# A change to a kernel

A Trainium2 kernel in raw Bass. Each change is traced through the code before it is run; then its result is given, and at the end why.

## The inputs

From the reference program:

~~~python
kernel_name = 'mk_recurrent_d2_jaxref_r4_14fd29'
~~~

The reference program's inputs, by name, type and shape:

~~~text
L0_attn_x: float32 [2, 2048, 256]
L0_attn_Wq: float32 [256, 256]
L0_attn_bq: float32 [256]
L0_attn_Wk: float32 [256, 256]
L0_attn_bk: float32 [256]
L0_attn_Wv: float32 [256, 256]
L0_attn_bv: float32 [256]
L0_attn_Wo: float32 [256, 256]
L0_attn_bo: float32 [256]
L0_attn_layerscale: float32 [256]
L0_ffn_router_weight: float32 [16, 256]
L0_ffn_e_bias: float32 [16]
L0_ffn_gate_w: float32 [16, 128, 256]
L0_ffn_up_w: float32 [16, 128, 256]
L0_ffn_down_w: float32 [16, 256, 128]
L0_ffn_sh_gate_w: float32 [256, 256]
L0_ffn_sh_up_w: float32 [256, 256]
L0_ffn_sh_down_w: float32 [256, 256]
L1_attn_k: float32 [2048, 256]
L1_attn_v: float32 [2048, 256]
L1_ffn_W1: float32 [1024, 256]
L1_ffn_b1: float32 [1024]
L1_ffn_W2: float32 [256, 1024]
L1_ffn_b2: float32 [256]
~~~

## The kernel

This version passes the check below. Parts that the changes do not touch are left out, as marked.

~~~python
from contextlib import ExitStack
import math
import concourse.bass as bass
from concourse import mybir
P = 128
D = 256
KC = D // P
B, S = 2, 2048
T = B * S
TT = T // P
G4 = 4
NCH = TT // G4
CW = G4 * P
# ... lines 14 to 23 left out
NB = 2048
# ... lines 25 to 39 left out
K_S = 1024.0
GRAM_S = 64.0
# ... lines 42 to 46 left out
def build(nc, a, out):
    with ExitStack() as ctx:
# ... lines 49 to 79 left out
        xT = [f16(reg_x, h * 4096, 4096).rearrange("p (k t) -> p k t", k=KC) for h in range(2)]
# ... lines 81 to 95 left out
        gram = [sb(f"gram{h}", [P, KC, D], F16) for h in range(2)]
# ... lines 97 to 135 left out
        att = reg_w[:, 0:1024].rearrange("p (r c) -> p r c", c=CW)
        ah = f16(reg_w, 1024, 1024).rearrange("p (r c) -> p r c", c=CW)
        al = f16(reg_w, 2048, 1024).rearrange("p (r c) -> p r c", c=CW)
# ... lines 139 to 145 left out
        sx_sg = kb1[:, 0:2048].bitcast(F32).rearrange("p (r c) -> p r c", c=CW)
        cross_h = kb1[:, 2048:4096].rearrange("p (b t e) -> p b t e", b=4, e=E)
        sx_t1 = reg_v[:, 0:1024].rearrange("p (r c) -> p r c", c=CW)
        sx_hh = reg_v[:, 1024:2048].rearrange("p (r c) -> p r c", c=CW)
        sx_hT = [f16(reg_v, 2048 + h * 1024, 1024).rearrange("p (r e c) -> p r e c", r=2, c=CW) for h in range(2)]
# ... lines 151 to 189 left out
        sums = ctx.enter_context(nc.psum_tensor("sums", [P, 4 * 512], F32))
        bank = ([ctx.enter_context(nc.psum_tensor(f"bank{i}", [P, 512], F32)) for i in range(4)] +
                [sums[:, i * 512:(i + 1) * 512] for i in range(4)])
        s_bank, a_bank = bank[:4], bank[4:]
# ... lines 194 to 204 left out
        KN = NB // P // 2
        kn = [[f16(reg_x, h * 4096 + k * 2048, 1024).rearrange("p (n d) -> p n d", d=D) for k in range(KC)]
# ... lines 207 to 221 left out
        def first_step(c):
            return isinstance(c, int) and c == 0
# ... lines 224 to 260 left out
        gram_mm, gram_hi, gram_lo = sem("gram_mm"), sem("gram_hi"), sem("gram_lo")
        tn_step, tn_sum, tn_dma, tn_made = sem("tn_step"), sem("tn_sum"), sem("tn_dma"), sem("tn_made")
        jobs = []
        def job(need, blocks, hi, lo, scale):
            jobs.append((need, blocks, hi, lo, scale))
        def blk(x3, t, k):
            return x3[:, t, k * P:(k + 1) * P]
        for n, w in enumerate((st_wq, st_wk)):
# ... lines 269 to 287 left out
        EX_AT = {4 + 2 * n: n for n in range(EX_JOBS)}
# ... lines 289 to 295 left out
        late_k = [[kbT[h][:, q * KN + 4 * n:q * KN + 4 * n + 4, :, :].rearrange("p n k c -> p (n k) c")
                   for n in range(2)] for h in (1, 0) for q in range(KC)]
        late = [to for c in range(S // CW) for to in [late_w[c]] + late_k[c]]
# ... lines 299 to 301 left out
        LATE_AT = {S // P * c + LATE_STEPS[n]: LATE_PER * c + n for c in range(S // CW) for n in range(LATE_PER)}
# ... lines 303 to 306 left out
        def w_bank(n):
            return a_bank[n % 3]
# ... lines 309 to 319 left out
        pj = {n: sem(f"pj_{n}") for n in ("mm", "mv", "ve", "rs", "nmr", "qkn", "vhi", "vlo", "tr", "qhi", "qlo")}
# ... lines 321 to 349 left out
        vb_hi, vb_lo = sem("vb_hi"), sem("vb_lo")
# ... lines 351 to 354 left out
        class Mix:
            def __init__(self, nch, nt, stat, mov, pass1, second, pass2, func, scale, bias, split):
                self.nch, self.nt = nch, nt
                self.side = bias is not None
# ... lines 359 to 373 left out
            def s_ps(self, j):
                if not self.side:
# ... lines 376 to 385 left out
        THREE = ((0, 0), (1, 0), (0, 1))
        at_mix = [Mix(S // CW, S // P,
                      lambda part, k, j: qkT[part][:, KC + k, j * P:(j + 1) * P],
                      lambda part, k, c: qkT[part][:, k, bass.ds(c * CW, CW)],
                      THREE, lambda part, j: vp[part][:, j, :], THREE,
                      ACT.Sigmoid, 1.0 / (X_S * X_S * math.sqrt(D)), lambda j: nlogs[:, 0:1], ATT_S)
                  for b in range(B)]
        ff_mix = Mix(NCH, FF // P,
                     lambda part, k, j: w1T[:, j, k, :],
                     lambda part, k, c: xT[part][:, k, bass.ds(c * CW, CW)],
                     ((0, 0), (0, 1)), lambda part, j: w2T[:, j, :], ((0, 0), (1, 0)),
                     ACT.Gelu, 1.0 / X_S, lambda j: b1c[:, j:j + 1], GE_S)
        bk_mix = Mix(NCH, NB // P,
                     lambda part, k, j: kbT[part][:, j, k, :],
                     lambda part, k, c: qsT[part][:, k, bass.ds(c * CW, CW)],
                     THREE, lambda part, j: vb[part][:, j, :], THREE,
                     ACT.Gelu, 1.0 / (QS_S * K_S), None, GE_S)
        bk_b2, bk_tanh, bk_silu = sem("bk_b2"), sem("bk_tanh"), sem("bk_silu")
        block = ctx.enter_context(nc.Block())
        end_x = [(ln["lo"], at(2 * NCH - 1)), (w_lo, WP_SLOT)]
        end_ex = [(ex["lo"], at(EX_JOBS - 1)), (ex["hi"], at(EX_JOBS - 1))]
        end_pj = [[(pj[n], at((b + 1) * (S // P) - 1)) for n in ("qlo", "vlo")] for b in range(B)]
        end_sc = [(q, 16 * TT) for q in xr_st]
        end_sh = [(shx["ev"], at(SX - 1)), (shx["lo"], at(SX - 1)), (rt_done, 1), (w_lo, W_SLOTS)]
        end_rt = [(rt_done, 2)]
        end_mo = [(rex["ev"], at(NSLOT_T // 2 - 1))] + [(q, 16 * (NSLOT_T // 4) + 16) for q in rex_st]
        end_late = [(tn_made, 2), (kn_step, 3 * KC)]
        VB_N = NB // P // NCH
# ... lines 414 to 419 stand in the diff
        @block.sync
        def _(sp):
            def load(dst, src, name, **how):
                sp.dma_start(dst, src, **how).then_inc(ld[name], 16)
            for q in shx_st + rex_st + cb_st + [q for m in mx_st for q in m]:
                sp.sem_inc(q, 16)
            def load_x_all(c):
                sp.dma_start(x_all[:, c, :, :], x_c[c]).then_inc(x_ld[c], 16)
            load_x_all(0)
            load_x_all(1)
            load(st_rw, a["L0_ffn_router_weight"], "rw")
            load_x_all(2)
            load(st_wq, rows(a["L0_attn_Wq"]), "qk")
            load(st_wk, rows(a["L0_attn_Wk"]), "qk")
            load(st_wo, rows(a["L0_attn_Wo"]), "o_v")
            load(st_wv, rows(a["L0_attn_Wv"]), "o_v")
            load(bvf[:, :], a["L0_attn_bv"].rearrange("(t p) -> p t", p=P), "vb", allow_slow_non_contiguous=True)
            load_x_all(3)
# ... lines 438 to 449 left out
            for n, name in enumerate(("L0_attn_bq", "L0_attn_bk")):
# ... lines 451 to 473 left out
            def load_xr(c, i, g, more):
                if not first_step(g):
# ... lines 476 to 502 left out
            def late_piece(n):
                if n < 8:
                    load(st_k[:, 2 * n:2 * n + 2, :], rows(a["L1_attn_k"])[:, 2 * n:2 * n + 2, :], "bank")
                elif n < 12:
                    r = slice(2 * (n - 8), 2 * (n - 8) + 2)
# ... lines 508 to 587 left out
            final = store_mix(bk_mix, out_c, 0, lambda i: fbuf[i])
            def out_halves(c, i):
                for h in range(2):
                    sp.wait_ge(bk_mix.evac_done, at(bk_mix.ch(c)) + h)
                    sp.dma_start(out_c[c][:, 2 * h:2 * h + 2, :], fbuf[i][:, 2 * h:2 * h + 2, :]
                                 ).then_inc(bk_mix.stored[i], 16)
# ... lines 594 to 601 left out
            sp.wait_ge(bk_mix.stored[0], bk_mix.st(NCH // 2))
            sp.wait_ge(bk_mix.stored[1], bk_mix.st(NCH // 2) + 16)
        @block.gpsimd
        def _(pool):
# ... lines 606 to 635 left out
            def bias_row(b):
                pool.wait_ge(rt_mm, NCH)
                pool.wait_ge(shx["gu"], at(SX // B * (b + 1) - 1))
                for h in range(2):
                    pool.memset(xT[h][0:1, 0, b * S:(b + 1) * S], 0.0 if h else X_S).then_inc(ones_row, 1)
# ... lines 641 to 666 left out
            def second_round():
                gate(pool, end_mix(at_mix[0]))
                pool.wait_ge(ld["bank"], 16 * 8)
                for k in range(KC):
                    src = st_k[:, k * KN:(k + 1) * KN, :]
                    pool.tensor_scalar(kn[0][k], src, K_S, None, ALU.mult).then_inc(kn_step, 1)
                    pool.wait_ge(kn_step, 3 * k + 1)
                    pool.tensor_scalar(src, src, K_S, None, ALU.mult).then_inc(kn_step, 1)
                    pool.wait_ge(kn_step, 3 * k + 2)
                    pool.tensor_tensor(kn[1][k], src, kn[0][k], ALU.subtract).then_inc(kn_step, 1)
# ... lines 677 to 696 left out
            for b in range(B):
# ... lines 698 to 701 left out
                def qk_rows(c, i, g, more):
# ... lines 703 to 714 left out
                    elif b == 1 and c < YR * TOPK:
# ... lines 716 to 749 left out
        def _(pe):
# ... lines 751 to 754 left out
            def turn_weights(s):
# ... lines 756 to 761 left out
                elif s < WP_SLOT:
                    need, blocks = jobs[s - 1][0:2]
# ... lines 764 to 767 left out
                    for n, b in enumerate(blocks):
                        mm = pe.transpose(w_bank(s)[:, n * P:(n + 1) * P], b, ident[:, :])
                else:
                    pe.wait_ge(w_lo, WO_SLOT + 1)
                    pe.wait_ge(nat_lo, 1)
                    for k in range(KC):
                        for n, (m, (x, y)) in enumerate([(m, p) for m in range(KC) for p in THREE]):
# ... lines 775 to 785 left out
            def route(c):
                pe.wait_ge(ln["lo"], at(2 * c + 1))
                pe.wait_ge(w_lo, RW + 1)
                for m in range(G4):
                    for n, (k, (x, y)) in enumerate([(k, p) for k in range(KC) for p in THREE]):
                        mm = pe.matmul(a_bank[3][:, bass.ds((c * G4 + m) * E, E)],
                                       xT[x][:, k, bass.ds(c * CW + m * P, P)], rwT[y][:, k, :],
# ... lines 793 to 804 left out
            def counts():
                pe.wait_ge(rt_sel, 1)
                pe.wait_ge(w_lo, W_SLOTS)
                for k in range(4):
                    mm = pe.matmul(a_bank[3][:, k:k + 1], sel_h[:, k * P:(k + 1) * P], ones_h[:, 0:1],
                                   start=True, stop=True)
                mm.then_inc(rt_cnt, 1)
                pe.matmul(a_bank[2][:, :], before_h[:, :], sel_h[:, :], start=True, stop=False)
            def counts_ahead():
                pe.wait_ge(rt_col, 1)
                pe.wait_ge(cross_made, 4)
                for k in range(4):
                    pe.matmul(a_bank[3][:, E:2 * E], cnt_cols[:, k, :], same_eh[:, :], start=(k == 0), stop=(k == 3))
                for k in range(4):
                    mm = pe.matmul(a_bank[2][:, :], cnt_cols[:, k, :],
                                   cross_h[:, k, :, :].rearrange("p t e -> p (t e)"), start=False, stop=(k == 3))
                mm.then_inc(rt_cnt, 1)
            def project(b, t, i):
# ... lines 823 to 826 left out
                for n, (k, (x, y)) in enumerate([(k, p) for k in range(KC) for p in THREE]):
                    mm = pe.matmul(s_bank[i % 4][:, :], xT[x][:, k, bass.ds(b * S + t * P, P)], wqkT[y][:, k, :],
                                   start=(n == 0), stop=(n == 5))
                pe.wait_ge(pj["vlo"], at(first_t + t - 2))
                v_ps = a_bank[2 + i % 2][:, 0:D]
                for n, (k, (x, y)) in enumerate([(k, p) for k in range(KC) for p in THREE]):
                    mm = pe.matmul(v_ps, xT[x][:, k, bass.ds(b * S + t * P, P)], wpT[y][:, k, :],
# ... lines 834 to 842 left out
            def shared_expert():
                def gate_up(c, e):
                    pe.wait_ge(shx["h"], at(2 * c + e - 2))
                    for half in range(2):
                        for n, (kc, (x, y)) in enumerate([(kc, q) for kc in range(KC) for q in THREE]):
                            mm = pe.matmul(s_bank[2 * e + half][:, :], gu[x][:, E + e, kc, half * IM:(half + 1) * IM],
                                           xT[y][:, kc, c * CW:(c + 1) * CW], start=(n == 0), stop=(n == 5))
                    mm.then_inc(shx["gu"], 1)
                def down(c):
                    pe.wait_ge(shx["lo"], at(2 * c + 1))
                    for h in range(2):
                        pe.wait_ge(shx["ev"], at(2 * (c - 1) + h))
                        for q in (2 * h, 2 * h + 1):
                            for n, (e, (x, y)) in enumerate([(e, q2) for e in range(2) for q2 in THREE]):
                                mm = pe.matmul(a_bank[h][:, (q % 2) * D:(q % 2 + 1) * D],
# ... lines 858 to 884 left out
            def routed_experts():
# ... lines 886 to 892 left out
                def gate_up(c, i, es):
                    pe.wait_ge(rex["xl"], at(c))
                    pe.wait_ge(rex["h"], at(c - 2))
                    for m in range(2):
                        for n, (kc, (x, y)) in enumerate([(kc, q) for kc in range(KC) for q in THREE]):
# ... lines 898 to 901 left out
                def down(c, i, es):
                    pe.wait_ge(rex["lo"], at(c))
                    pe.wait_ge(rex["ev"], at(c - 2))
                    for m in range(2):
                        for n, (x, y) in enumerate(THREE):
                            mm = pe.matmul(a_bank[i][:, m * D:(m + 1) * D], ex_buf[3][x][:, i, m * P:(m + 1) * P],
# ... lines 908 to 929 left out
            def split_expert(k):
                if k in EX_AT:
                    need, blocks, _ = ex_job(EX_AT[k])
                    pe.wait_ge(ld[need], 32)
                    pe.wait_ge(ex["lo"], at(EX_AT[k] - 1))
                    for n, w in enumerate(blocks):
                        mm = pe.transpose(bank[3][:, n * P:(n + 1) * P], w, ident[:, :])
                    mm.then_inc(ex["turned"], 1)
            def beside_first(k):
                split_expert(k)
                if k == S // CW * (S // P) - 2:
                    pe.wait_ge(mx_act, at(at_mix[0].step(S // CW - 1, S // P - 2)))
# ... lines 942 to 952 left out
            def first(m, c, j, tile_ready=None, chunk_ready=None, cols=None):
                k = m.step(c, j)
                s_ps, back = m.s_ps(j)
                if first_step(c) and tile_ready:
                    tile_ready(j)
                if chunk_ready and j == 0:
                    chunk_ready(c)
                pe.wait_ge(m.act_done, at(k - back))
                seq = [(kc, q) for kc in range(KC) for q in m.pass1]
                for n, (kc, (x, y)) in enumerate(seq):
                    mm = pe.matmul(s_ps[:, :], m.stat(x, kc, j), m.mov(y, kc, c if cols is None else cols),
                                   start=(n == 0), stop=(n == len(seq) - 1))
                mm.then_inc(m.first_done, 1)
            def attention_loop(m, tile_ready, rows_ready, beside):
                def second(c, j):
                    k = m.step(c, j)
                    pe.wait_ge(m.lo_done, at(k))
                    rows_ready(j)
                    if j == 0:
                        pe.wait_ge(m.evac_read, at(m.ch(c - 2)))
                    for q in range(G4):
                        for n, (x, y) in enumerate(m.pass2):
                            mm = pe.matmul(sums[:, bass.ds((c & 1) * (2 * 512) + q * D, D)],
# ... lines 976 to 978 left out
                                           skip_group_check=True)
                    mm.then_inc(m.second_done, 1)
                with pe.Fori(0, m.nch) as c:
                    for j in range(m.nt):
                        if j + 2 < m.nt:
                            tile_ready(j + 2)
                            first(m, c, j + 2)
                        else:
                            with pe.If_lt(pe.to_reg(c), m.nch - 1):
                                first(m, c + 1, j + 2 - m.nt, cols=(c + 1) & (m.nch - 1))
                        second(c, j)
                        beside(c, j)
            def mix(m, at_step=None, tile_ready=None, rows_ready=None, chunk_ready=None, sums_free=None, side=None,
                    head=2, ahead=None):
                def second(c, i, j):
                    k = m.step(c, j)
                    pe.wait_ge(m.lo_done, at(k))
                    if first_step(c) and rows_ready:
                        rows_ready(j)
                    if j == 0:
                        pe.wait_ge(m.evac_read, at(m.ch(c - 2)))
                        if sums_free:
                            sums_free(c)
                    for q in range(G4):
                        for n, (x, y) in enumerate(m.pass2):
                            part = (ah, al)[x]
                            mm = pe.matmul(a_bank[2 * i + q // 2][:, (q % 2) * D:(q % 2 + 1) * D],
                                           part[:, j % 4, q * P:(q + 1) * P], m.second(y, j),
                                           start=(j == 0 and n == 0 and q % 2 == 0),
                                           stop=(j == m.nt - 1 and n == len(m.pass2) - 1 and q % 2 == 1),
                                           skip_group_check=True)
                        if q == 1 and m is bk_mix and isinstance(c, int) and c == NCH - 1 and j == m.nt - 1:
                            mm.then_inc(m.second_done, 1)
                    mm.then_inc(m.second_done, 1)
                def chunk(c, i, g, more):
                    for j in range(m.nt):
                        if j + 2 < m.nt:
                            first(m, c, j + 2, tile_ready, chunk_ready)
                        elif more or i == 0:
                            first(m, c + 1, j + 2 - m.nt, tile_ready, chunk_ready)
                        elif ahead:
                            ahead(j + 2 - m.nt)
                        second(c, i, j)
                        if at_step:
                            at_step(m.nt * c + j)
                        if side:
                            side(c, i, j)
                by(pe, m.nch, 2, chunk, head=head)
# ... lines 1027 to 1029 left out
            for b in range(B):
# ... lines 1031 to 1034 left out
                def tile_ready(j):
# ... lines 1036 to 1039 left out
                def rows_ready(j):
# ... lines 1041 to 1043 left out
                def turn_qk(t, i, g, more):
                    if more or i == 0:
                        project(b, t + 3, i + 3)
                    if not more and i >= 2:
                        first(at_mix[b], 0, i - 2, tile_ready)
# ... lines 1049 to 1057 left out
                if b == 0:
                    mix(at_mix[b], beside_first, tile_ready, rows_ready)
                else:
                    attention_loop(at_mix[b], tile_ready, rows_ready, turn_late)
                before = end_mix(at_mix[b])
                if b == 0:
                    pe.wait_ge(mx_act, at(at_mix[0].step(S // CW - 1, S // P - 1)))
                    gate(pe, end_ex)
                    routed_experts()
                    before = []
            pe.wait_ge(mx_evac, at(at_mix[1].ch(S // CW - 2)))
            def rows_turned(c):
                pe.wait_ge(q4["l1"], at(2 * c + 1))
            def turn_x(c, b, ps):
                pe.wait_ge(q4["xn"], at(c))
                for m in range(2):
                    for k in range(KC):
                        mm = pe.transpose(ps[:, k * D + m * P:k * D + (m + 1) * P],
                                          xn_rows(c)[:, 2 * b + m, k * P:(k + 1) * P], ident[:, :])
                mm.then_inc(q4["t1"], 1)
            def turn_queries(c, b, ps):
                pe.wait_ge(q4["qs"], at(c))
                for m in range(2):
                    for k in range(KC):
                        mm = pe.transpose(ps[:, k * D + m * P:k * D + (m + 1) * P],
                                          qs[:, 2 * b + m, k * P:(k + 1) * P], ident[:, :])
# ... lines 1084 to 1090 stand in the diff
                if j in (0, 2) and c + 1 < NCH and not (first_step(c) and j == 0):
                    if j:
                        pe.wait_ge(q4["l1"], at(2 * (c + 1)))
                    else:
                        pe.wait_ge(q4["l1"] if c < 2 else q4["l2"], at(1 if c < 2 else 2 * (c - 2) + 1))
                    turn_x(c + 1, j // 2, s_bank[3])
                if j in (4, 6) and c:
                    if j == 6:
                        pe.wait_ge(q4["l2"], at(2 * (c - 1)))
                    elif c + 1 < NCH:
                        pe.wait_ge(q4["l1"], at(2 * (c + 1) + 1))
                    else:
                        pe.wait_ge(q4["l2"], at(2 * (c - 2) + 1))
                    turn_queries(c - 1, j // 2 - 2, s_bank[3])
                gram_products(c, i, j)
            def gram_products(c, i, j):
                if not 2 <= j < 2 + G4:
                    return
# ... lines 1109 to 1119 stand in the diff
                pe.wait_ge(q4["l2"], at(2 * c + 1))
            def fourth_free(j):
                if j == 3:
                    pe.wait_ge(q4["l2"], at(2 * (NCH - 2) + 1))
            def open_bank(j):
                pe.wait_ge(mx_act, at(ff_mix.step(NCH - 1, FF // P - 2)))
# ... lines 1126 to 1132 stand in the diff
            def beside_bank(c, i, j):
                if first_step(c) and j == 5:
                    pe.wait_ge(mx_read, at(ff_mix.ch(NCH - 1)))
                    for b in range(2):
# ... lines 1137 to 1145 stand in the diff
                gram_part(ps, y, [m for m in range(NB // P) if m % KN < 2], True, False)
            pe.wait_ge(late_out, len(late))
            for b in range(2):
                turn_x(0, b, s_bank[2 + b])
            others = [m for m in range(NB // P) if m % KN >= 2]
            gram_part(cross_ps, 1, others, False, True).then_inc(gram_mm, 1)
# ... lines 1152 to 1160 stand in the diff
            for j in range(2):
                first(ff_mix, 0, j, None, rows_turned)
# ... lines 1163 to 1169 stand in the diff
                  pj["qkn"], pj["vhi"], pj["qhi"], mx_act)
            def copy(out_ap, in_ap, scale, done):
                act.activation(out_ap, in_ap, ACT.Copy, scale=scale).then_inc(done, 1)
            act.wait_ge(consts, 1)
            act.activation(thr[:, 0:1], onesf[:, 0:1], ACT.Identity, bias=nlogs[:, 0:1], scale=nlogs[:, 0:1])
            def weights_hi(s):
                if s == BIAS_SLOT:
                    act.wait_ge(ld["small"], 16 * 7)
                    copy(wqkT[0][0:1, 0, :], bqk[:, :], WQK_S, w_hi)
                    return
                act.wait_ge(w_turned, s + 1)
                if s == RW:
                    copy(rwT[0][:, :, :], w_bank(s)[:, 0:2 * E].rearrange("p (k c) -> p k c", k=KC), WQK_S, w_hi)
                elif s == WP_SLOT:
                    copy(wpT[0][:, :, :], w_ps(s), WP_S / (WQK_S * WO_S), w_hi)
                else:
                    copy(jobs[s - 1][2], w_ps(s), jobs[s - 1][4], w_hi)
                if s == WV_AT:
                    act.wait_ge(less_first, 4)
                    copy(wv[0][:, :, :], st_wv, WQK_S, nat_hi)
            def hi_of(c, i, b, banks, dst, scale, turned, done):
                act.wait_ge(turned, at(2 * c + b))
                copy(dst[0][:, :, bass.ds(c * CW + b * D, D)], banks[b][:, :].rearrange("p (k c) -> p k c", k=KC),
# ... lines 1193 to 1210 left out
            for c in range(NCH):
# ... lines 1212 to 1214 left out
                for b in range(2):
                    hi_of(c, i, b, s_bank[2 * i:2 * i + 2], xT, X_S, ln["mm"], ln["hi"])
# ... lines 1217 to 1220 left out
            act.activation(scores[:, :], a_bank[3][:, :], ACT.Sigmoid, scale=1.0 / QK_PS).then_inc(rt_sig, 1)
# ... lines 1222 to 1228 left out
            def inner_hi(expert, c, i):
# ... lines 1230 to 1232 left out
                copy(hT[0][:, i, :], h_bank[i][:, 0:D], 1.0, m["hi"])
            def shared_expert():
# ... lines 1235 to 1239 left out
                def product_hi(c, e):
                    act.wait_ge(shx["h"], at(2 * c + e))
                    act.wait_ge(shx["dn"], at(2 * (c - 2) + 1))
                    copy(sx_hT[0][:, c % 2, e, :], sx_hh[:, e, :], 1.0, shx["hi"])
                def rows_out(c, h):
                    act.wait_ge(shx["dn"], at(2 * c + h))
                    act.wait_ge(shx_st[h], 16 * c + 16)
                    copy(sres[h], a_bank[h][:, :].rearrange("p (m d) -> p m d", m=2), 1.0 / (H_S * WQK_S), shx["ev"])
# ... lines 1248 to 1266 left out
            def values_hi(b, t, i):
                act.wait_ge(pj["mm"], at(b * (S // P) + t))
                copy(vp[0][:, bass.ds(t, 1), :].rearrange("p o e -> p (o e)"), a_bank[2 + i % 2][:, 0:D],
                     V_S / VP_PS, pj["vhi"])
            def routed_experts():
                def rows_hi(c, i):
                    act.wait_ge(rex["xt"], at(c))
                    act.wait_ge(rex["gu"], at(c - 2))
                    copy(xgT[0][:, i, :, :], s_bank[2 + i][:, :].rearrange("p (k c) -> p k c", k=KC), X_S, rex["xh"])
                def rows_out(c, i, g):
                    act.wait_ge(rex["dn"], at(c))
                    act.wait_ge(rex_st[i % 2], 32 * g + 16 * (i // 2) + 16)
                    copy(yres[:, i % 2, :, :], a_bank[i % 2][:, :].rearrange("p (m d) -> p m d", m=2),
                         1.0 / (H_S * WQK_S), rex["ev"])
                def step(c, i, g, more):
# ... lines 1282 to 1286 left out
                    if not first_step(c):
# ... lines 1288 to 1291 left out
                store_rows(0, S // CW - 1, 1)
# ... lines 1293 to 1299 left out
            def expert_hi(c, j):
                n = EX_AT.get(S // P * c + j - 3)
                if n is not None:
                    act.wait_ge(ex["turned"], at(n))
                    copy(ex_job(n)[2][0], side_ps, WQK_S, ex["hi"])
# ... lines 1305 to 1309 left out
            def sigmoid_step(c, j):
                if j % 2 == 0 and not (first_step(c) and j < 4):
                    experts_sigmoid(c * (S // P // 2) + j // 2 - 2, j // 2 % 2)
            def store_rows(b, c, i):
                act.wait_ge(mx_evac, at(at_mix[b].ch(c)))
                act.dma_start(one(s0_c, b * (S // CW) + c), at_rows[b][i]).then_inc(at_mix[b].stored[i], 16)
# ... lines 1316 to 1321 left out
            def mix(m, at_chunk=None, store=None, at_step=None, side=None):
                def chunk(c, i, g, more):
                    for j in range(m.nt):
                        if j == 6 and at_chunk:
                            at_chunk(c, i, g)
                        if j == 6 and store is not None and not first_step(c):
                            store_rows(store, c - 1, 1 - i)
                        if at_step:
                            at_step(c, j)
                        if m is ff_mix or not first_step(c) or j >= 2:
                            attend(m, c, j)
                        if side:
                            side(c, j)
                by(act, m.nch, 2, chunk, head=m.nch - 2 if m is ff_mix else 2)
                if at_step:
                    for j in range(2 if store == 1 else 4):
                        at_step(m.nch, j)
            shared_expert()
            before = end_sh
            for b in range(B):
# ... lines 1342 to 1352 left out
                def rows_hi(t, i, g, more):
# ... lines 1354 to 1359 left out
                    if b == 0 and first_step(t):
                        act.wait_ge(rt_done, 2)
                    act.wait_ge(pj["tr"], at(first_t + t))
                    copy(qkT[0][:, :, bass.ds(t * P, P)],
# ... lines 1364 to 1371 left out
                mix(at_mix[b], store=b, at_step=sigmoid_step if b == 1 else expert_hi,
                    side=late_copy if b == 1 else None)
# ... lines 1374 to 1387 left out
            def half_cols(c, b):
                return slice(c * CW + b * D, c * CW + (b + 1) * D)
            def rows_hi(c, b, ps):
                act.wait_ge(q4["t1"], at(2 * c + b))
                copy(xT[0][:, :, half_cols(c, b)], ps[:, :].rearrange("p (k c) -> p k c", k=KC), 1.0, q4["h1"])
# ... lines 1393 to 1399 left out
            def queries_hi(c, b, ps):
                act.wait_ge(q4["t2"], at(2 * c + b))
                copy(qsT[0][:, :, half_cols(c, b)], ps[:, :].rearrange("p (k c) -> p k c", k=KC), 1.0, q4["h2"])
            def bank_hi(c):
                act.wait_ge(ld["vb"], 32)
                copy(vb[0][:, c * VB_N:(c + 1) * VB_N, :], st_vb[:, c * VB_N:(c + 1) * VB_N, :], K_S, vb_hi)
            def ff_rows(c):
                i = c % 2
                act.wait_ge(mx_second, at(ff_mix.step(c, FF // P - 1)))
                act.wait_ge(ff_mix.stored[i], ff_mix.st(c // 2))
                for h in range(2):
                    ins = act.activation(ff_out[i][:, 2 * h:2 * h + 2, :],
                                         a_bank[2 * i + h][:, :].rearrange("p (o d) -> p o d", o=2), ACT.Copy,
                                         scale=1.0 / GE_S)
                ins.then_inc(mx_read, 1)
                act.wait_ge(mx_read, at(ff_mix.ch(c)))
                act.sem_inc(mx_evac, 1)
            def side(c, j):
                if j == 0 and c > 1:
                    queries_hi(c - 2, 1, s_bank[3])
                elif j == 1 and c:
                    ff_rows(c - 1)
                elif j in (2, 4) and c + 1 < NCH:
# ... lines 1423 to 1430 stand in the diff
                    norm_x1(c + 2)
            act.wait_ge(at_mix[1].stored[0], at_mix[1].st(S // CW // 2))
            norm_x1(0)
            store_rows(1, S // CW - 1, 1)
            for b in range(2):
                rows_hi(0, b, s_bank[2 + b])
            norm_x1(1)
            sigmoid_step(S // CW, 2)
            act.activation(ident_m[:, :], ident[:, :], ACT.Copy, scale=MIX_S)
            act.wait_ge(gram_mm, 1)
# ... lines 1441 to 1447 stand in the diff
            attend(bk_mix, 0, 1)
# ... lines 1449 to 1454 stand in the diff
                act.wait_ge(bk_b2, at(c))
                act.wait_ge(bk_silu, at(c - 2))
                act.activation(tbuf[i], gl[i], ACT.Tanh, scale=0.5).then_inc(bk_tanh, 1)
            mix(bk_mix, tanh_half, side=last_queries_hi)
        @block.vector
        def _(dve):
            dve.memset(onesf[:, :], 1.0)
            dve.memset(nlogs[:, :], -math.log(S)).then_inc(consts, 1)
            open_(dve, ex["lo"], *(ln[n] for n in ("mv", "nmr", "lo")),
                  *(pj[n] for n in ("mv", "ve", "nmr", "vlo", "qlo")),
                  shx["t1"], shx["h"], *(rex[n] for n in ("t1", "h", "lo")), rex["xl"], cb_step, cb_done,
                  *(q4[n] for n in ("x1", "mv", "ve", "nmr", "l1", "nn", "l2")), bk_b2, bk_silu,
                  mx_hi, mx_lo, mx_read, mx_evac)
            def low(out_ap, in_ap, scale, hi_ap, done=None):
                ins = dve.scalar_tensor_tensor(out=out_ap, in0=in_ap, scalar=scale, in1=hi_ap, op0=ALU.mult,
                                               op1=ALU.subtract)
                if done is not None:
                    ins.then_inc(done, 1)
# ... lines 1473 to 1480 left out
            def weights_lo(s):
                dve.wait_ge(w_hi, s + 1)
                if s == RW:
                    low(rwT[1][:, :, :], w_bank(s)[:, 0:2 * E].rearrange("p (k c) -> p k c", k=KC), WQK_S,
                        rwT[0][:, :, :], w_lo)
                elif s < WP_SLOT:
                    low(jobs[s - 1][3], w_ps(s), jobs[s - 1][4], jobs[s - 1][2], w_lo)
                elif s == WP_SLOT:
                    low(wpT[1][:, :, :], w_ps(s), WP_S / (WQK_S * WO_S), wpT[0][:, :, :], w_lo)
                else:
                    low(wqkT[1][0:1, 0, :], bqk[:, :], WQK_S, wqkT[0][0:1, 0, :], w_lo)
                if s == WV_AT:
                    dve.wait_ge(nat_hi, 1)
                    low(wv[1][:, :, :], st_wv, WQK_S, wv[0][:, :, :], nat_lo)
# ... lines 1495 to 1520 left out
            def low_of(c, i, b, banks, dst, scale, his, done):
                dve.wait_ge(his, at(2 * c + b))
                cols = bass.ds(c * CW + b * D, D)
                low(dst[1][:, :, cols], banks[b][:, :].rearrange("p (k c) -> p k c", k=KC), scale,
                    dst[0][:, :, cols], done)
# ... lines 1526 to 1537 left out
            for c in range(NCH):
                i = c % 2
                for b in range(2):
                    low_of(c, i, b, s_bank[2 * i:2 * i + 2], xT, X_S, ln["hi"], ln["lo"])
# ... lines 1542 to 1563 left out
            def routing():
# ... lines 1565 to 1605 left out
                dve.tensor_copy(cnt_cols, spread(a_bank[3][:, 0:4].rearrange("p (b o) -> p b o", o=1), 2, P)
# ... lines 1607 to 1620 left out
                total = a_bank[3][:, E:2 * E]
# ... lines 1622 to 1634 left out
                ins = dve.tensor_tensor(cnt, a_bank[2][:, :].rearrange("p (t e) -> p t e", e=E),
# ... lines 1636 to 1659 left out
            def inner(expert, c, i):
                m, (sg, t1, hh, hT), h_bank = expert
                ps = s_bank[i][:, :].rearrange("p (e c) -> p e c", e=2)
                t3 = t1[:, i, :].rearrange("p (e c) -> p e c", e=2)
                dve.wait_ge(m["sig"], at(c))
                dve.tensor_tensor(t3, sg[:, i, :].rearrange("p (e c) -> p e c", e=2), ps[:, :, 0:IM], ALU.mult
# ... lines 1666 to 1668 left out
                dve.scalar_tensor_tensor(out=hh[:, i, :].rearrange("p (e c) -> p e c", e=2), in0=t3,
                                         scalar=H_S / (QK_PS * QK_PS), in1=ps[:, :, IM:2 * IM],
                                         op0=ALU.mult, op1=ALU.mult).then_inc(m["h"], 1)
            def inner_lo(expert, c, i):
                m, (sg, t1, hh, hT), h_bank = expert
                dve.wait_ge(m["hi"], at(c))
                low(hT[1][:, i, :], h_bank[i][:, 0:D], 1.0, hT[0][:, i, :], m["lo"])
# ... lines 1676 to 1693 left out
            def slot_rows_lo(c, i):
                dve.wait_ge(rex["xh"], at(c))
                low(xgT[1][:, i, :, :], s_bank[2 + i][:, :].rearrange("p (k c) -> p k c", k=KC), X_S,
# ... lines 1697 to 1729 left out
            def combine(c, j):
# ... lines 1731 to 1734 left out
                if not first_step(t):
# ... lines 1736 to 1747 left out
            def split_step(m, c, j):
# ... lines 1749 to 1754 left out
                low(al[:, j % 4, :], att[:, j % 2, :], m.split, ah[:, j % 4, :], m.lo_done)
            def mix(m, evac, at_chunk=None, at_step=None, ahead_of_last=None, side=None, bias=None):
                def split(c, j):
                    split_step(m, c, j)
                def chunk(c, i, g, more):
                    for j in range(2, m.nt):
                        if j == 3 and bias:
                            bias(c, i, g)
                        if j == 7 and at_chunk:
                            at_chunk(c, i, g)
                        split(c, j)
                        if at_step:
                            at_step(c, j)
                        if side:
                            side(c, j)
                    if more or i == 0:
                        for j in range(2):
                            split(c + 1, j)
                            if at_step:
                                at_step(c + 1, j)
                            if side:
                                side(c + 1, j)
                    if ahead_of_last and not more and i == 1:
                        ahead_of_last()
                    if evac:
                        dve.wait_ge(m.second_done, at(m.step(c, m.nt - 1)))
                        dve.wait_ge(m.stored[i], m.st(g))
                        evac(m, c, i)
                for j in range(2):
                    if m is ff_mix:
                        split(0, j)
                        side(0, j)
                    if at_step:
                        at_step(0, j)
                by(dve, m.nch, 2, chunk, head=m.nch - 2 if m is ff_mix else 2 if side or at_step is expert_lo else 0)
# ... lines 1790 to 1797 left out
            def expert_lo(c, j):
                k = S // P * c + j
                n = EX_AT.get(k - 2)
                if n is not None:
                    hi, lo = ex_job(n)[2]
                    dve.wait_ge(ex["hi"], at(n))
                    low(lo, side_ps, WQK_S, hi, ex["lo"])
# ... lines 1805 to 1810 left out
            def half(h, i):
                return a_bank[2 * i + h][:, :].rearrange("p (o d) -> p o d", o=2)
# ... lines 1813 to 1824 left out
            def add_up(c, ms=range(G4)):
# ... lines 1826 to 1828 left out
                rows_ = slice(ms[0], ms[-1] + 1)
# ... lines 1830 to 1857 left out
            def combine_and_first_rows(c, j):
                if isinstance(c, int) and S // P * c + j == S // CW * (S // P) - 1:
                    return
                combine(c, j)
                if isinstance(c, int) and S // P * c + j in ROWS_AT:
# ... lines 1863 to 1866 left out
                    elif n == 18:
# ... lines 1868 to 1873 left out
            for b in range(B):
# ... lines 1875 to 1881 left out
                def row_moments(t, i):
# ... lines 1883 to 1887 left out
                    low(vp[1][:, rows_t, :].rearrange("p o e -> p (o e)"), a_bank[2 + i % 2][:, 0:D], V_S / VP_PS,
# ... lines 1889 to 1894 left out
                def rows_lo(t, i, g, more):
# ... lines 1896 to 1902 left out
                    cols = bass.ds(t * P, P)
                    low(qkT[1][:, :, cols], qk_ps(i, more)[:, :].rearrange("p (k c) -> p k c", k=2 * KC), X_S,
                        qkT[0][:, :, cols], pj["qlo"])
# ... lines 1906 to 1914 left out
                if b == 0:
                    mix(at_mix[b], evac_attention, at_step=expert_lo, ahead_of_last=first_slot)
                else:
                    mix(at_mix[b], evac_attention, at_step=combine_and_first_rows, ahead_of_last=second_moments)
# ... lines 1919 to 1922 left out
            def rows_lo2(c, b, ps):
                cols = slice(c * CW + b * D, c * CW + (b + 1) * D)
                dve.wait_ge(q4["h1"], at(2 * c + b))
                low(xT[1][:, :, cols], ps[:, :].rearrange("p (k c) -> p k c", k=KC), 1.0, xT[0][:, :, cols], q4["l1"])
            def queries_lo(c, b, ps):
                cols = slice(c * CW + b * D, c * CW + (b + 1) * D)
                dve.wait_ge(q4["h2"], at(2 * c + b))
                low(qsT[1][:, :, cols], ps[:, :].rearrange("p (k c) -> p k c", k=KC), 1.0, qsT[0][:, :, cols],
                    q4["l2"])
            def norms(c, b):
# ... lines 1933 to 1935 left out
                for m in (2 * b, 2 * b + 1):
                    ins = dve.tensor_tensor_reduce(out=junk[m % 2], in0=a_bank[2 * (1 - i) + b][:, (m % 2) * D:(m % 2 + 1) * D],
                                                   in1=xn_rows(c)[:, m, :], scale=1.0 / (QS_S * QS_S * GRAM_S * NB),
# ... lines 1939 to 1941 left out
            def bank_lo(c):
                dve.wait_ge(vb_hi, at(c))
                low(vb[1][:, c * VB_N:(c + 1) * VB_N, :], st_vb[:, c * VB_N:(c + 1) * VB_N, :], K_S,
                    vb[0][:, c * VB_N:(c + 1) * VB_N, :], vb_lo)
            def side(c, j):
                if j == 0 and c > 1:
                    queries_lo(c - 2, 1, s_bank[3])
                if j in (2, 4) and c + 1 < NCH:
                    rows_lo2(c + 1, j // 2 - 1, s_bank[3])
                if j == 6 and c:
                    queries_lo(c - 1, 0, s_bank[3])
                if c + 2 < NCH:
                    if j == 0:
                        add_up(c + 2)
                    elif j in (1, 3):
                        row_stats(c + 2, range(j - 1, j + 1))
                    elif j == 4:
                        row_moments2(c + 2)
                    elif j == 6:
                        if first_step(c):
                            for i in range(2):
                                dve.wait_ge(cb_st[i], 16 * (TT // 2) + 16)
# ... lines 1964 to 1983 stand in the diff
                dve.wait_ge(bk_ld[i], X0 + 32 * g + 32)
                dve.tensor_tensor(gl[i], gl[i], spread(b2_b[:, :].rearrange("p (o d) -> p o d", o=1), 1, G4), ALU.add
                                  ).then_inc(bk_b2, 1)
            def silu2(c, i, g):
                dve.wait_ge(bk_tanh, at(c))
                dve.scalar_tensor_tensor(out=gl[i], in0=tbuf[i], scalar=1.0, in1=gl[i], op0=ALU.add, op1=ALU.mult
                                         ).then_inc(bk_silu, 1)
            def evac_bank(m, c, i):
                dve.wait_ge(bk_silu, at(c))
                if isinstance(c, int) and c == NCH - 1:
                    for h in range(2):
                        m2 = slice(2 * h, 2 * h + 2)
                        dve.wait_ge(m.second_done, at(m.step(c, m.nt - 1)) + h)
                        dve.scalar_tensor_tensor(out=gl[i][:, m2, :], in0=half(h, i), scalar=0.5 / (GE_S * K_S),
                                                 in1=gl[i][:, m2, :], op0=ALU.mult, op1=ALU.mult
                                                 ).then_inc(m.evac_read, 1)
                        dve.wait_ge(m.evac_read, at(m.ch(c)) + h)
                        dve.tensor_tensor(fbuf[i][:, m2, :], gl[i][:, m2, :], xl[i][:, m2, :], ALU.add
                                          ).then_inc(m.evac_done, 1)
                    return
                for h in range(2):
                    ins = dve.scalar_tensor_tensor(out=gl[i][:, 2 * h:2 * h + 2, :], in0=half(h, i),
                                                   scalar=0.5 / (GE_S * K_S), in1=gl[i][:, 2 * h:2 * h + 2, :],
# ... lines 2007 to 2010 left out
            mix(bk_mix, evac_bank, silu2, side=last_queries_lo, bias=add_bias2)
# ... lines 2012 to 2030 left out
~~~

## The check

Each version is built for the chip and then run in the instruction-level simulator with its race detector on. The run must end, and the outputs must be finite and agree with the reference within bounds. A version can fail by a data race, a semaphore race, a deadlock, NaN or inf, wrong values, a read of memory that it has not written, or a refusal by the build. The simulator fills memory that was never written with NaN and refuses most reads of bytes that still belong to an earlier tile.

## Change 1, to the kernel above

~~~diff
--- before.py
+++ after.py
@@ -414,6 +414,10 @@
         def qk_ps(i, more):
             return s_bank[3] if i == 3 and not more else a_bank[i % 2]
         gram_ps, cross_ps = (sums[:, n * 512:(n + 1) * 512].rearrange("p (k c) -> p k c", k=KC) for n in range(2))
+        gram_cols = [slice(0, P), slice(0, D)]
+        def blocks(r, off_diagonal):
+            b = r.rearrange("p k (n c) -> p (k n) c", c=P)
+            return b[:, 2:3, :] if off_diagonal else b[:, 0:4:3, :]
         cross_m, ident_m = wpT[0], before_h
         def end_mix(m):
             return [(m.evac_done, at(m.ch(m.nch - 1)))] + [(q, m.st(m.nch // 2)) for q in m.stored]
@@ -1084,7 +1088,7 @@
                 mm.then_inc(q4["t2"], 1)
             def products_read(c):
                 if c == 0:
-                    pe.wait_ge(gram_lo, 1)
+                    pe.wait_ge(gram_lo, 2)
                 else:
                     pe.wait_ge(q4["nn"], at(2 * (c - 1) + 1))
             def beside_ff(c, i, j):
@@ -1109,11 +1113,12 @@
                 t = j - 2
                 if t == 0:
                     pe.wait_ge(mx_read, at(ff_mix.ch(c - 1)))
-                    pe.wait_ge(gram_lo, 1)
-                for n, (k, (x, y)) in enumerate([(k, p) for k in range(KC) for p in THREE]):
-                    mm = pe.matmul(a_bank[2 * (1 - i) + t // 2][:, (t % 2) * D:(t % 2 + 1) * D],
-                                   xT[x][:, k, c * CW + t * P:c * CW + (t + 1) * P], gram[y][:, k, :],
-                                   start=(n == 0), stop=(n == 5))
+                    pe.wait_ge(gram_lo, 2)
+                for n, (k, (x, y)) in enumerate([(k, p) for k in (1, 0) for p in THREE]):
+                    ps = a_bank[2 * (1 - i) + t // 2][:, (t % 2) * D:(t % 2 + 1) * D]
+                    mm = pe.matmul(ps[:, gram_cols[k]], xT[x][:, k, c * CW + t * P:c * CW + (t + 1) * P],
+                                   gram[y][:, k, gram_cols[k]], start=(n == 0), stop=(n == 5),
+                                   skip_group_check=True)
                 if t % 2:
                     mm.then_inc(q4["gm"], 1)
             def queries_ready(c):
@@ -1126,7 +1131,6 @@
                 first(bk_mix, 0, j, fourth_free, queries_ready)
             def bank_sums_free(c):
                 if first_step(c):
-                    pe.wait_ge(vb_lo, NCH)
                     pe.wait_ge(q4["nn"], at(2 * NCH - 1))
                 elif isinstance(c, int) and c == 1:
                     pe.wait_ge(q4["l2"], at(2 * NCH - 1))
@@ -1137,9 +1141,10 @@
                         turn_queries(NCH - 1, b, a_bank[2 + b])
             def gram_part(ps, y, row_tiles, begin, end):
                 for k in range(KC):
+                    cols = slice(0, D) if y else gram_cols[k]
                     for n, m in enumerate(row_tiles):
-                        mm = pe.matmul(ps[:, k, :], kn[0][m // KN][:, m % KN, k * P:(k + 1) * P],
-                                       kn[y][m // KN][:, m % KN, :], start=(begin and k == 0 and n == 0),
+                        mm = pe.matmul(ps[:, k, cols], kn[0][m // KN][:, m % KN, k * P:(k + 1) * P],
+                                       kn[y][m // KN][:, m % KN, cols], start=(begin and k == 0 and n == 0),
                                        stop=(end and k == KC - 1 and n == len(row_tiles) - 1), skip_group_check=True)
                 return mm
             for y, ps in ((1, cross_ps), (0, gram_ps)):
@@ -1152,9 +1157,9 @@
             gram_part(gram_ps, 0, others, False, False)
             pe.wait_ge(gram_hi, 1)
             for k in range(KC):
-                pe.matmul(gram_ps[:, k, :], ident_m[:, :], cross_m[:, k, :], start=False, stop=False,
-                          skip_group_check=True)
-                for n in range(KC):
+                pe.matmul(gram_ps[:, k, gram_cols[k]], ident_m[:, :], cross_m[:, k, gram_cols[k]], start=False,
+                          stop=False, skip_group_check=True)
+                for n in range(k + 1):
                     mm = pe.matmul(gram_ps[:, k, n * P:(n + 1) * P], cross_m[:, n, k * P:(k + 1) * P], ident_m[:, :],
                                    start=False, stop=(k == KC - 1 and n == KC - 1), skip_group_check=True)
             mm.then_inc(gram_mm, 1)
@@ -1163,7 +1168,9 @@
             turn_x(1, 0, s_bank[3])
             mix(ff_mix, chunk_ready=rows_turned, sums_free=products_read, side=beside_ff, head=NCH - 2,
                 ahead=open_bank)
-            mix(bk_mix, tile_ready=fourth_free, chunk_ready=queries_ready, sums_free=bank_sums_free, side=beside_bank)
+            def values_ready(j):
+                pe.wait_ge(vb_lo, j // VB_N + 1)
+            mix(bk_mix, tile_ready=fourth_free, rows_ready=values_ready, chunk_ready=queries_ready, sums_free=bank_sums_free, side=beside_bank)
         @block.scalar
         def _(act):
             open_(act, ln["xn"], ln["hi"], ex["hi"], *(m[n] for m in (shx, rex) for n in ("sig", "hi", "ev")), rex["xh"], cb_sig, q4["xn"], vb_hi, q4["h1"], q4["qs"], q4["h2"], bk_tanh,
@@ -1423,8 +1430,8 @@
                     rows_hi(c + 1, j // 2 - 1, s_bank[3])
                 elif j == 3 and c:
                     scale_queries(c - 1)
-                elif j == 5:
-                    bank_hi(c)
+                elif j == 5 and c >= NCH - 2:
+                    bank_hi(c - (NCH - 2))
                 elif j == 6 and c:
                     queries_hi(c - 1, 0, s_bank[3])
                 elif j == 7 and c + 2 < NCH:
@@ -1441,7 +1448,8 @@
             copy(cross_m[:, :, :], cross_ps, 1.0 / MIX_S, gram_hi)
             act.activation(thr[:, 0:1], onesf[:, 0:1], ACT.Gelu)
             act.wait_ge(gram_mm, 2)
-            copy(gram[0][:, :, :], gram_ps, GRAM_S / (K_S * K_S), gram_hi)
+            for off in (False, True):
+                copy(blocks(gram[0][:, :, :], off), blocks(gram_ps, off), (1 + off) * GRAM_S / (K_S * K_S), gram_hi)
             mix(ff_mix, side=side)
             attend(bk_mix, 0, 0)
             queries_hi(NCH - 2, 1, s_bank[3])
@@ -1449,6 +1457,8 @@
             scale_queries(NCH - 1)
             ff_rows(NCH - 1)
             def last_queries_hi(c, j):
+                if first_step(c) and j < NCH - 2:
+                    bank_hi(j + 2)
                 if first_step(c) and j in (9, 10):
                     queries_hi(NCH - 1, j - 9, a_bank[j - 7])
             def tanh_half(c, i, g):
@@ -1964,20 +1974,24 @@
                         shifts(c + 2, c % 2, q4)
                 if j in (5, 7):
                     norms(c, j // 2 - 2)
-                if j == 7:
-                    bank_lo(c)
+                if j == 7 and c >= NCH - 2:
+                    bank_lo(c - (NCH - 2))
             shifts(1, 1, q4)
             combine(S // CW - 1, S // P - 1)
             for b in range(2):
                 rows_lo2(0, b, s_bank[2 + b])
             experts_silu(TT - 1, (TT - 1) % 2)
-            dve.wait_ge(gram_hi, 2)
-            low(gram[1][:, :, :], gram_ps, GRAM_S / (K_S * K_S), gram[0][:, :, :], gram_lo)
+            dve.wait_ge(gram_hi, 3)
+            for off in (False, True):
+                low(blocks(gram[1][:, :, :], off), blocks(gram_ps, off), (1 + off) * GRAM_S / (K_S * K_S),
+                    blocks(gram[0][:, :, :], off), gram_lo)
             mix(ff_mix, None, side=side)
             split_step(bk_mix, 0, 0)
             queries_lo(NCH - 2, 1, s_bank[3])
             split_step(bk_mix, 0, 1)
             def last_queries_lo(c, j):
+                if first_step(c) and 2 <= j < NCH:
+                    bank_lo(j)
                 if first_step(c) and j in (10, 11):
                     queries_lo(NCH - 1, j - 10, a_bank[j - 8])
             def add_bias2(c, i, g):
~~~

### Trace

1. Hunks in order.
- 414: new `gram_cols` (k=0: columns 0:128; k=1: 0:256) and `blocks`, a view of four 128-column blocks b0..b3 = (k, n).
- 1084 and 1109: PE waits `gram_lo` 2 instead of 1. The `gram_products` order becomes k = 1, 0, with output and moving operand cut to `gram_cols[k]`.
- 1126: `pe.wait_ge(vb_lo, NCH)` removed.
- 1137: `gram_part` cuts columns for y=0 (`gram_ps`); `cross_ps` stays full.
- 1152: the identity matmul is cut to `gram_cols[k]`; the transposing matmuls run `n in range(k + 1)`.
- 1163: `values_ready` waits `vb_lo` per row tile j of `bk_mix`.
- 1423 and 1449: `bank_hi` moves on ACT; `vb_hi`, `vb[0]`, `st_vb`.
- 1441: the `gram[0]` copy becomes two, so `gram_hi` gains an increment.
- 1964: `bank_lo` moves on DVE; it waits `gram_hi` 3 and issues two `low` on `gram_lo`.

2. Constants: KC=2, TT=32, NCH=8, NB//P=16, `VB_N`=16//8=2, `bk_mix.nt`=16. `gram_ps` is `sums[:, 0:512]`, that is `a_bank[0]`; `cross_ps` is `a_bank[1]`.

3. Is the algebra kept? `norms` reduces the product rows against `xn_rows(c)`, giving xᵀGx. With halves x0, x1 this is x0ᵀG00x0 + x1ᵀG11x1 + 2·x1ᵀG10x0 for symmetric G. `gram[:, k, n]` holds G[k·128+p, n]. `0:4:3` selects b0 (G00) and b3 (G11) at scale 1; `2:3` selects b2 (G10) at scale 2. The new product gives columns 0:128 = x1·2G10 + x0·G00 and columns 128:256 = x1·G11, and the dot with x matches the formula. G is hiᵀhi + C + Cᵀ, which is symmetric. The doubled fp16 block is 2·64·G10 in size, an off-diagonal sum smaller than the diagonal entries near 64·2048·var that already fit; the data scale is not printed.

4. Is `gram_ps` complete on b0, b2, b3? `gram_part` with y=0 writes k=0 columns 0:128 (b0) and k=1 columns 0:256 (b2, b3). The only `start` is k=0, n=0 of the first call. The Trainium skill, PSUM — Partial Sum Buffer, states that a first matmul clears the written-bits of the whole bank on the quadrants it touches, and later matmuls overwrite where a bit is clear. So the first k=1 matmul overwrites b2 and b3, and the rest add. Identity matmuls add C at b0, b2 and b3. Transposes: k=0, n=0 adds C00ᵀ to b0; k=1, n=0 uses `cross_m[:, 0, 128:256]` = C01, giving C01ᵀ = (Cᵀ)10 into b2; k=1, n=1 fills b3. The last `mm` is still k=1, n=1, carrying `stop` and `gram_mm`.

5. Is b1 read? It stays unwritten in `gram_ps`, `gram[0]` and `gram[1]`. ACT and DVE read only `blocks(...)`. PE reads `gram[y][:, 0, 0:128]` and `gram[y][:, 1, 0:256]`. `cross_m[:, 0, 128:256]` comes from the full copy of `cross_ps`. No printed access reaches b1.

6. Accumulation in `gram_products`: n=0 is k=1, full 256 columns, `start=True`; n=1, 2 add; n=3..5 (k=0) add onto columns 0:128, whose bits n=0 set. For t=1 the `start` clears the bank's bits after t=0's group has all six matmuls issued; its data stay. `skip_group_check=True` covers the narrower closing matmul. The order (1, 0) is what keeps columns 128:256 defined.

7. Counts of `gram_hi` and `gram_lo`. `gram_hi`: 1 after `cross_m`, then 2 and 3; PE waits 1, and increment 2 lies behind `gram_mm` 2, which PE raises only after that wait. DVE's wait for 3 follows both ACT copies, so ACT and DVE do not share bank `a_bank[0]` in time. `gram_lo` reaches 2 after both `low`; `products_read(0)` holds PE's first write of `a_bank[0]` until then. The two copies and the two lows write disjoint blocks, so neighbours on one engine do not conflict. The operands are 3-D views, the diagonal ones with a 384-element step, element-aligned, with one PSUM input each.

8. Moved `bank_hi`. ff chunk 6 at j=5 gives piece 0, chunk 7 gives piece 1 (ACT's `head` is `m.nch - 2`, so c=6, 7 form the tail; `by` is left out, and the passing code already compares `c + 1 < NCH` there). In `bk_mix`, `side(c, j)` on ACT runs for every j, also j=0, 1 where `attend` is skipped, so j=0..5 gives pieces 2..7. Eight increments in piece order; `bank_lo(c)` waits `vb_hi` at `at(c)` as before.

9. Moved `bank_lo`. DVE `side(c, 7)` with c=6, 7 gives pieces 0, 1, provided FF//P ≥ 8, which the old `j == 7` already needed. In `bk_mix`, chunk 0 runs j from 2, so j=2..7 gives pieces 2..7; `side(c + 1, j)` has c+1=1 and fails `first_step`. `vb_lo` counts pieces in order up to 8.

10. Does PE wait enough? `second(0, j)` reads `vb[part][:, j, :]`, piece j//2, and waits `vb_lo ≥ j//2 + 1`: j=0 needs 1, j=4 needs 3, j=15 needs 8. `low` reads `vb[0]` after `vb_hi`, so the hi half is covered through DVE. Later chunks follow chunk 0 on PE, after the wait for 8. This replaces the removed wait.

11. Can the waits cycle? Piece p≥2 comes on DVE after `split(0, p)`, which needs `attend(0, p)`, which needs `first(0, p)`, issued on PE before `second(0, p−2)`. PE needs piece p first at j=2p ≥ p−2, so `first(0, p)` is already issued. `split(0, p)` may wait for `second(0, p−4)`, needing piece (p−4)//2 < p. `bank_hi(p)` sits after `attend(0, p−2)`, ahead of what `bank_lo(p)` precedes. For p=7: ACT after `attend(0,5)`, DVE after `split(0,7)`, PE at j=14. The chain moves forward at each link.

12. Does `st_vb` survive into `bk_mix`? It is now read as late as j=7 of bank chunk 0, where before the last read was ff chunk 7. A write to the same bytes in that window (`gl`, `xl`, `tbuf` writes, `add_bias2` at j=3 among them) would race or corrupt it. The definition of `st_vb` and of those buffers is left out, as are the SP gates for `bk_ld`. The `vb` writes only move later, which shortens their life. Any other waiter on `vb_lo` or `vb_hi` is not printed; both still get eight increments from the pieces.

13. Weighing. The printed lines show consistent counts, a correct triangular form, no read of b1 and no cycle. The riskiest new access is PE's read of `vb` in bank chunk 0, closed by `pe.wait_ge(vb_lo, j // VB_N + 1)`; next is the overwrite of `a_bank[0]`, closed by `pe.wait_ge(gram_lo, 2)`. What stays open is the unprinted placement of `st_vb`, which would show as a data race. The version is expected to pass.

Verdict before the run: it passes the check (chance of passing: 66 in 100).

### Result

The version passed the check. It also gave the right result on a Trainium2 chip.

## Why change 1 passed

A near version failed with a data race:

~~~text
PsumBankConflict: PSUM bank conflict (core 0): DVE READ(sums) and the earlier Activation READ(sums) both use PSUM bank 0, partitions 0-31, and nothing orders them: the earlier instruction is Activation instruction #743 and engine DVE is only synchronized with Activation instructions through #742.
Prior Instruction I-13412 : ACT Activation out=[dt.float16@gram0_set+256:[[512, 128], [1, 128]]] in=[dt.float32@sums_set+256:[[2048, 128], [1, 128]], 0, 0.0001220703125, 0] func=ActivationFunctionType.Copy  update:S[gram_hi]++1
[cut]
~~~

From that version to this one:

~~~diff
--- before.py
+++ after.py
@@ -1982,6 +1982,6 @@
                 rows_lo2(0, b, s_bank[2 + b])
             experts_silu(TT - 1, (TT - 1) % 2)
+            dve.wait_ge(gram_hi, 3)
             for off in (False, True):
-                dve.wait_ge(gram_hi, 2 + off)
                 low(blocks(gram[1][:, :, :], off), blocks(gram_ps, off), (1 + off) * GRAM_S / (K_S * K_S),
                     blocks(gram[0][:, :, :], off), gram_lo)
~~~

The weakest place is PSUM bank 0, where `gram_ps` lives (`sums[:, 0:512]`). The change splits both ACT's copy into `gram[0]` and DVE's `low` into `gram[1]` into two instructions, and all four read that bank. `gram_hi` counts 1 after the `cross_m` copy, 2 after the diagonal copy and 3 after the off-diagonal copy. `dve.wait_ge(gram_hi, 3)` holds both `low` until ACT has finished with the bank.

The near version waited `gram_hi, 2 + off` inside the loop. Its first `low` needed only 2, enough for the data it takes from `gram[0]`, while ACT's second copy could still be reading. The message names that copy: I-13412 writes `gram0_set+256` and reads `sums_set+256`, 128 elements, block `2:3`, at scale 0.0001220703125 = 2·64/1024². DVE was synchronized through #742 and the copy is #743. The DVE instruction is cut from the message; it is the first `low`, the only DVE instruction between the wait for 2 and the wait for 3.

The rule comes from the Trainium skill, PSUM — Partial Sum Buffer, and the message agrees: two engines on one bank and quadrant collide even when both read and their columns are disjoint. The near version on a chip: not run. In the original kernel `dve.wait_ge(gram_hi, 2)` followed ACT's single copy and gave the same protection.

The trace in hindsight. Step 7 decided it: the wait for 3 keeps ACT and DVE apart on `a_bank[0]`. Step 6 is false in its last sentence, that the order (1, 0) is what keeps columns 128:256 defined: by the rule of step 4 a `start` on the narrower k=0 matmul would also clear the bits of the whole bank, and the first k=1 matmul would overwrite those columns. Step 11 is loose in "needing piece (p−4)//2 < p": for p=2, 3 the step four back lies in `ff_mix`, which reads `w2T`, no `vb` piece; the formula holds for p≥4 and no cycle follows. Step 3's "near 64·2048·var" follows from `GRAM_S`, `K_S` and `NB`; the value of var is not printed, and that the doubled off-diagonal block is smaller was an assumption about the data. Steps 8, 9 and 11 rested on left-out `by`, `FF`, `split_step` and `attend`. The result settles step 12's doubt about `st_vb` and step 3's fp16 range for these inputs. Step 13 ranked the `vb` read riskiest, while the near version broke on bank 0.

To carry over. When one evacuation of a PSUM bank is split into several instructions on ScalarE and VectorE, check that the second engine's first read waits for the first engine's last access to that bank, not only for the piece whose data it needs.
